# A change to a kernel

A Trainium2 kernel in raw Bass. Each change is traced through the code before it is run; then its result is given, and at the end why.

## The inputs

From the reference program:

~~~python
kernel_name = 'mk_adaln_d1_jaxref_r8_1d2f2d'
~~~

The reference program's inputs, by name, type and shape:

~~~text
L0_attn_tokens: float32 [32, 256, 128]
L0_attn_norm_w: float32 [128]
L0_attn_Wq: float32 [128, 1024]
L0_attn_Wkv: float32 [128, 2048]
L0_attn_Wout: float32 [1024, 128]
L0_attn_Wg: float32 [128, 16]
L0_ffn_Wg: float32 [128, 512]
L0_ffn_bg: float32 [512]
L0_ffn_Wu: float32 [128, 512]
L0_ffn_bu: float32 [512]
L0_ffn_Wd: float32 [512, 128]
L0_ffn_bd: float32 [128]
L0_ffn_Wq: float32 [128, 512]
L0_ffn_keys: float32 [4, 64, 2, 64]
L0_ffn_down_embed: float32 [512, 128]
L0_ffn_up_embed: float32 [512, 128]
L0_c: float32 [32, 128]
L0_wmod: float32 [128, 768]
~~~

## The kernel

This version passes the check below. Parts that the changes do not touch are left out, as marked.

~~~python
import concourse.bass as bass
from concourse import mybir
from contextlib import ExitStack
F32 = mybir.dt.float32
F32R = mybir.dt.float32r
ALU = mybir.AluOpType
ACT = mybir.ActivationFunctionType
AX_X = mybir.AxisListType.X
B, N, D = 32, 256, 128
P = 128
TB = N // P
H, DH = 16, 64
NP = H // 2
DI = H * DH
BLOCKS = TB * (TB + 1) // 2
SW = BLOCKS * P
F = 512
FC = F // P
NE = 512
EC = NE // P
RH, NK, KD, TK = 4, 64, 64, 8
NX = NE // NK
NCAND = 20
SCALE = float(DH) ** -0.5
GV = 2 * DI
VCUT = (0, 4, 10, H)
NV = len(VCUT) - 1
LN_EPS = 1e-5
RMS_EPS = 2.0 ** -23
MASKED = -1e30
LARGEST = 3e38
NW = 4
BANK = 512
NMOD = 7
SHARED = (1, 3, 5, 7)
SA, CA, GA, GD, GB, COL = range(NMOD - 1)
def program(nc, x, norm_w, Wq, Wkv, Wout, Wgate, fWg, fbg, fWu, fbu, fWd, fbd, fWq, keys,
            down, up, cond, wmod, out):
    ctx = ExitStack()
    with ctx:
        def sb(name, shape, dt=F32):
            return ctx.enter_context(nc.sbuf_tensor(name, shape, dt))
        def sem(name):
            return ctx.enter_context(nc.semaphore(name))
        ident = sb("ident", [P, P])
# ... lines 46 to 54 left out
        w_d = sb("w_d", [P, FC, D])
        w_up = sb("w_up", [P, EC, D])
        def parts(name, shape):
            return sb(name + "_high", shape, F32R), sb(name + "_low", shape, F32R)
# ... lines 59 to 77 left out
        mods_dram = nc.dram_tensor("mods_dram", [B, NMOD * D], F32, kind="Internal").ap()
# ... lines 79 to 95 left out
        qk = sb("qk", [P, 4, 2 * N])
# ... lines 97 to 110 left out
        h2T = parts("h2T", [P, N])
        sh = sb("sh", [P, TB, 2 * RH, NK])
        ex = sb("ex", [P, TB, 2 * RH, NK])
# ... lines 114 to 117 left out
        top8 = sb("top8", [P, TB, RH, TK])
        zz = sb("zz", [P, TB, RH])
        rz = sb("rz", [P, TB, RH])
        fsum = sb("fsum", [P, TB, RH, NX, NK])
        fexp = sb("fexp", [P, TB, RH, NE])
        junk = sb("junk", [P, NE])
        wsum = sb("wsum", [P, TB, NE])
        tot = sb("tot", [P, TB])
        u_sb = sb("u_sb", [P, FC, N])
        g_t = sb("g_t", [P, FC, N])
        d_t = sb("d_t", [P, TB, NE])
        eT = sb("eT", [P, TB, EC, P])
        yo = sb("yo", [P, TB, D])
        spare1 = fsum[:, :, :, :, :].rearrange("p k h i j -> p (k h i j)")
        w_qkv = spare1[:, 0:3 * DI + H]
        spare2 = fexp[:, :, :, :].rearrange("p k h e -> p (k h e)")
        w_g, w_u, w_down, w_sim = (spare2[:, n * F:(n + 1) * F] for n in range(4))
        pS = ctx.enter_context(nc.psum_tensor("pS", [P, 2, 2, BANK], F32))
        pW = [ctx.enter_context(nc.psum_tensor(f"pW{n}", [P, BANK], F32)) for n in range(NW)]
        load_c, load_wmod, load_bd, load_nw = sem("load_c"), sem("load_wmod"), sem("load_bd"), sem("load_nw")
        load_q, load_k, load_gv, load_keys = sem("load_q"), sem("load_k"), sem("load_gv"), sem("load_keys")
        load_down, load_w = sem("load_down"), sem("load_w")
        nwq_ready, qkv_high, qkv_low = sem("nwq_ready"), sem("qkv_high"), sem("qkv_low")
        const_pool, const_dve = sem("const_pool"), sem("const_dve")
        su_pe, su_act, su_dve = sem("su_pe"), sem("su_act"), sem("su_dve")
        mods_stored = sem("mods_stored")
        per = {}
        def ev(name, n):
            s = sem(name)
            per[name] = (s, n)
            return name
        def at(name, batch, k):
            return batch * per[name][1] + k
        def S(name):
            return per[name][0]
        x_loaded, res_loaded = ev("x_loaded", 16), ev("res_loaded", 16)
        col_loaded = ev("col_loaded", 16)
        modA_loaded, modB_loaded, modC_loaded = ev("modA_loaded", 16), ev("modB_loaded", 16), ev("modC_loaded", 16)
        out_stored = ev("out_stored", 16)
# ... lines 157 to 163 left out
        t_full, pT_ready = ev("t_full", NP), ev("pT_ready", NP)
        coef_ready = ev("coef_ready", NP)
        xT_high, h2T_high, h2T_mod = ev("xT_high", 1), ev("h2T_high", 1), ev("h2T_mod", 1)
# ... lines 167 to 169 left out
        top_d_ready, tops_ready = ev("top_d_ready", 1), ev("tops_ready", 1)
        cand_ready, rz_ready = ev("cand_ready", 1), ev("rz_ready", 1)
        f_ready = [ev(f"f{k}_ready", 1) for k in range(TB)]
# ... lines 173 to 178 left out
        eo_ready = [ev(f"eo{k}_ready", 1) for k in range(TB)]
        y_gated = ev("y_gated", 1)
        order = [("V", 0, 0), ("QK", 2, 0), ("QK", 3, 0), ("V", 3, 0), ("PV", 6, -1), ("GU", 1, -2),
                 ("PV", 7, -1), ("D", 0, -2), ("V", 1, 0), ("D", 1, -2), ("GU", 2, -2), ("op", 0, -1),
                 ("PV", 0, 0), ("PV", 1, 0), ("QK", 4, 0), ("GU", 3, -2), ("QK", 5, 0), ("V", 4, 0),
                 ("hT", 0, -1), ("PV", 2, 0), ("QK", 6, 0), ("V", 2, 0), ("sim", 0, -1), ("V", 5, 0),
                 ("QK", 7, 0), ("PV", 3, 0), ("sim", 1, -1), ("ET", 0, -2), ("PV", 4, 0), ("PV", 5, 0),
                 ("xT", 0, 1), ("ET", 1, -2), ("y", 0, -2), ("GU", 0, -1), ("QK", 0, 1), ("QK", 1, 1)]
        assert len(order) % NW == 0, len(order)
        bank_of, off_of, place, count = {}, {}, {}, {}
        for n, (name, k, off) in enumerate(order):
            key = (n % NW, off)
            bank_of[name, k], off_of[name, k] = n % NW, off
            place[name, k] = count.get(key, 0)
            count[key] = place[name, k] + 1
        work_full = {key: ev(f"work_full{key[0]}_{key[1] + 2}", n) for key, n in count.items()}
        work_free = {key: ev(f"work_free{key[0]}_{key[1] + 2}", n) for key, n in count.items()}
        class Work:
            def __init__(self, eng, i):
                self.eng, self.i = eng, i
            def live(self, off):
                return not isinstance(self.i, int) or 0 <= self.i + off < B
            def has(self, name, k=0):
                return self.live(off_of[name, k])
            def key(self, name, k):
                return bank_of[name, k], off_of[name, k]
            def batch(self, name, k=0):
                return self.i + off_of[name, k]
            def bank(self, name, k=0):
                return pW[bank_of[name, k]]
            def before(self, name, k):
                mine = [j for j in order if bank_of[j[0], j[1]] == bank_of[name, k]]
                n = [j[:2] for j in mine].index((name, k))
                for back in range(1, 4 * len(mine)):
                    turns, m = divmod(n - back, len(mine))
                    pn, pk, off = mine[m]
                    if self.live(turns + off):
                        return pn, pk, turns + off
                return None
            def wait_free(self, name, k=0, after=(), off=None):
                need = {}
                prev = self.before(name, k)
                for pn, pk, turn in [(*j, off) for j in after] + ([prev] if prev else []):
                    key = self.key(pn, pk)
                    need[key] = max(need.get(key, (turn, 0)), (turn, place[pn, pk] + 1))
                for key, (turn, n) in need.items():
                    e = work_free[key]
                    self.eng.wait_ge(S(e), at(e, self.i + turn, n))
            def filled(self, ins, name, k=0):
                ins.then_inc(S(work_full[self.key(name, k)]), 1)
            def wait_full(self, name, k=0, b=None):
                e = work_full[self.key(name, k)]
                self.eng.wait_ge(S(e), at(e, self.batch(name, k) if b is None else b, place[name, k] + 1))
            def release(self, ins, name, k=0):
                ins.then_inc(S(work_free[self.key(name, k)]), 1)
            def wait_released(self, name, k=0, b=None):
                e = work_free[self.key(name, k)]
                self.eng.wait_ge(S(e), at(e, self.batch(name, k) if b is None else b, place[name, k] + 1))
        def cols_of(k):
            return slice(k * P, (2 * k + 1) * P)
        def den(p):
            return pS[:, p % 2, :, SW:SW + TB]
        def run(eng, body, first=3, tail=1):
            for i in range(-1, first):
                body(i)
            with eng.Fori(first, B - tail) as i:
                body(i)
            for i in range(B - tail, B + 2):
                body(i)
        block = ctx.enter_context(nc.Block())
        @block.sync
        def _(sp):
            sp.dma_start(x_in[:, :, :], x[0:1].rearrange("o (k p) d -> p (o k) d", p=P)).then_inc(S(x_loaded), 16)
            sp.dma_start(nw[:, :], norm_w.rearrange("(d o) -> d o", o=1), allow_slow_non_contiguous=True).then_inc(load_nw, 16)
            for a in range(2):
                sp.dma_start(fwq_sb[:, :, a, :], fWq[:, a * RH * KD:(a + 1) * RH * KD].rearrange("d (h n) -> d h n", h=RH)).then_inc(load_keys, 16)
# ... lines 255 to 262 left out
            sp.dma_start(w_u[:, :], fWu).then_inc(load_w, 16)
            sp.dma_start(b_g[:, :], fbg.rearrange("(c p) -> p c", p=P), allow_slow_non_contiguous=True).then_inc(load_w, 16)
            sp.dma_start(b_u[:, :], fbu.rearrange("(c p) -> p c", p=P), allow_slow_non_contiguous=True).then_inc(load_w, 16)
            sp.dma_start(w_d[:, :, :], fWd.rearrange("(c p) n -> p c n", p=P)).then_inc(load_w, 16)
            sp.dma_start(w_up[:, :, :], up.rearrange("(c p) n -> p c n", p=P)).then_inc(load_w, 16)
            def load_modA(b):
                sp.dma_start(modA[:, :, :].rearrange("p m d -> p (m d)"),
                             mods_dram[bass.ds(b, 1), SA * D:(CA + 1) * D].broadcast_to([P, 2 * D])).then_inc(S(modA_loaded), 16)
            def body(i):
                w = Work(sp, i)
# ... lines 273 to 280 left out
                if w.live(0):
# ... lines 282 to 284 left out
                    if w.live(-1):
                        sp.wait_ge(S(h2T_high), at(h2T_high, i - 1, 1))
                    sp.dma_start(col[:, :], mods_dram[bass.ds(i, 1), COL * D:(COL + 2) * D].rearrange("o (d m) -> d (o m)", m=2)).then_inc(S(col_loaded), 16)
                if w.live(-2):
# ... lines 289 to 301 left out
        def _(pool):
# ... lines 303 to 323 left out
            def body(i):
                w = Work(pool, i)
                f, g = i - 1, i - 2
                def candidates():
                    if w.live(-2):
                        pool.wait_ge(S(tops_ready), at(tops_ready, g, 1))
                        kh = TB * RH
                        tx, ty = tops[:, 0], tops[:, 1]
                        c = cand[:, :, :, :].rearrange("p k h n -> p (k h) n")
                        nc.gpsimd.tensor_tensor(c[:, :, 0:8], ty, tx[:, :, 0:1].broadcast_to([P, kh, 8]), ALU.mult)
                        nc.gpsimd.tensor_tensor(c[:, :, 8:12], ty[:, :, 0:4], tx[:, :, 1:2].broadcast_to([P, kh, 4]), ALU.mult)
                        nc.gpsimd.tensor_tensor(c[:, :, 12:16].rearrange("p n (a b) -> p n a b", a=2),
                                                tx[:, :, 2:4].unsqueeze(3).broadcast_to([P, kh, 2, 2]),
                                                ty[:, :, 0:2].unsqueeze(2).broadcast_to([P, kh, 2, 2]), ALU.mult)
                        nc.gpsimd.tensor_tensor(c[:, :, 16:20], tx[:, :, 4:8], ty[:, :, 0:1].broadcast_to([P, kh, 4]),
                                                ALU.mult).then_inc(S(cand_ready), 1)
                def products(k):
                    if w.live(-2):
                        for h in range(RH):
                            ins = nc.gpsimd.tensor_tensor(
                                fsum[:, k, h], ex[:, k, h, 0:NX].unsqueeze(2).broadcast_to([P, NX, NK]),
                                ex[:, k, RH + h, :].unsqueeze(1).broadcast_to([P, NX, NK]), ALU.mult)
                        ins.then_inc(S(f_ready[k]), 1)
# ... lines 347 to 352 left out
                def add_heads(k):
                    if w.live(-2):
                        pool.wait_ge(S(pool_sum[k]), at(pool_sum[k], g, 1))
                        for h in range(0, RH, 2):
                            ins = nc.gpsimd.tensor_tensor(fexp[:, k, h, :], fexp[:, k, h, :], fexp[:, k, h + 1, :], ALU.add)
                        ins.then_inc(S(pool_sum[k]), 1)
                        pool.wait_ge(S(pool_sum[k]), at(pool_sum[k], g, 2))
                        nc.gpsimd.tensor_tensor(wsum[:, k, :], fexp[:, k, 0, :], fexp[:, k, 2, :], ALU.add).then_inc(S(wsum_ready[k]), 1)
                def fold(k):
                    if w.live(-2):
                        pool.wait_ge(S(tot_ready[k]), at(tot_ready[k], g, 1))
                        apart()
                        nc.gpsimd.tensor_scalar(wsum[:, k, NE - 1:NE], wsum[:, k, NE - 1:NE], tot[:, k:k + 1], float(RH),
                                                ALU.subtract, ALU.add).then_inc(S(pool_sum[k]), 1)
                        pool.wait_ge(S(pool_sum[k]), at(pool_sum[k], g, 3))
                        w.wait_released("D", k, g)
                        nc.gpsimd.tensor_tensor(d_t[:, k, :], d_t[:, k, :], wsum[:, k, :], ALU.mult).then_inc(S(eo_ready[k]), 1)
                def rstd1():
                    if w.live(1):
                        pool.wait_ge(S(rstd1_in), at(rstd1_in, i + 1, 1))
                        apart()
                        nc.gpsimd.tensor_scalar(ve1[:, :], mv1[:, :, 1], LN_EPS, None, ALU.add).then_inc(S(pool_chain1), 1)
                        pool.wait_ge(S(pool_chain1), at(pool_chain1, i + 1, 1))
                        nc.gpsimd.tensor_tensor(rs1[:, :], ve1[:, :], expo[:, :], ALU.pow).then_inc(S(rstd1_out), 1)
                def rms1():
                    if w.live(1):
                        pool.wait_ge(S(rstd1_in), at(rstd1_in, i + 1, 2))
                        apart()
                        nc.gpsimd.tensor_scalar(me1[:, :], ms1[:, :], 1.0 / D, RMS_EPS, ALU.mult, ALU.add).then_inc(S(pool_chain1), 1)
                        pool.wait_ge(S(pool_chain1), at(pool_chain1, i + 1, 2))
                        nc.gpsimd.tensor_tensor(rr1[:, :], me1[:, :], expo[:, :], ALU.pow).then_inc(S(rstd1_out), 1)
                def rstd2():
                    if w.live(-1):
                        pool.wait_ge(S(rstd2_in), at(rstd2_in, f, 1))
                        apart()
                        nc.gpsimd.tensor_scalar(ve2[:, :], mv2[:, :, 1], LN_EPS, None, ALU.add).then_inc(S(pool_chain2), 1)
                        pool.wait_ge(S(pool_chain2), at(pool_chain2, f, 1))
                        nc.gpsimd.tensor_tensor(rs2[:, :], ve2[:, :], expo[:, :], ALU.pow).then_inc(S(rstd2_out), 1)
                def add_bias():
                    if w.live(-2):
                        w.wait_released("op", 0, g)
                        pool.wait_ge(S(modB_loaded), at(modB_loaded, g, 16))
                        if w.live(-3):
                            w.wait_released("y", 0, g - 1)
                        nc.gpsimd.tensor_tensor(x2g[:, :, :], x2[:, :, :], modB[:, 1:2, :].broadcast_to([P, TB, D]),
                                                ALU.add).then_inc(S(x2g_ready), 1)
                candidates()
                products(0)
                products(1)
                weigh(0)
                add_bias()
                add_heads(0)
                fold(0)
                rstd2()
                weigh(1)
                rstd1()
                add_heads(1)
                rms1()
                fold(1)
# ... lines 412 to 415 left out
        def _(act):
            act.dma_start(c_sb[:, :], cond).then_inc(load_c, 16)
            act.dma_start(wmod_sb[:, :], wmod).then_inc(load_wmod, 16)
            act.dma_start(bd_sb[:, :], fbd.rearrange("(o d) -> o d", o=1).broadcast_to([B, D])).then_inc(load_bd, 16)
            act.wait_ge(load_c, 16)
            nc.scalar.activation(c_th[:, :], c_sb[:, :], ACT.Tanh, scale=0.5).then_inc(su_act, 1)
            def prepare():
                act.wait_ge(su_pe, 6)
                nc.scalar.copy(w_sim[:, 0:RH * NK], pS[:, 0, 0, 0:RH * NK])
                nc.scalar.copy(w_sim[:, RH * NK:2 * RH * NK], pS[:, 0, 1, 0:RH * NK]).then_inc(su_act, 1)
                act.wait_ge(load_gv, 32)
                nc.scalar.activation(s_qkv[0][:, GV:], w_qkv[:, GV:], ACT.Copy, scale=nw[:, 0:1]).then_inc(qkv_high, 1)
                act.wait_ge(su_pe, 7)
                nc.scalar.copy(w_down[:, :], pS[:, 1, 0, :]).then_inc(su_act, 1)
            def body(i):
                w = Work(act, i)
                f, g = i - 1, i - 2
                def evacuate(dst, src, name, k=0):
                    w.wait_full(name, k)
                    w.release(nc.scalar.copy(dst, src), name, k)
                def weighted(p):
                    if w.has("PV", p):
                        evacuate(aoT[:, p, :], w.bank("PV", p)[:, 0:N], "PV", p)
                def copy_transposes(p, off):
                    if w.live(off):
                        b = i + off
                        act.wait_ge(S(t_full), at(t_full, b, p + 1))
                        nc.scalar.copy(pT[:, p % 2], pS[:, p % 2, :, 0:SW]).then_inc(S(pT_ready), 1)
                def exp_scores(p):
                    if w.live(0):
                        act.wait_ge(S(max_ready), at(max_ready, i, p + 1))
                        for h in range(2):
                            for k in range(TB):
# ... lines 449 to 451 left out
                def scale_head(p):
                    if w.live(0):
                        act.wait_ge(S(coef_ready), at(coef_ready, i, p + 1))
                        for k in range(TB):
                            ins = nc.scalar.activation(p_sb[:, p % 2, 1, cols_of(k)], pS[:, p % 2, 1, cols_of(k)], ACT.Copy, scale=coef[:, p % 2, 1, k:k + 1])
                        ins.then_inc(S(p1_ready), 1)
                def queries(p):
                    if w.has("QK", p):
                        evacuate(qk[:, p % 4, :], w.bank("QK", p)[:, :], "QK", p)
                def values(n):
                    if w.has("V", n):
                        k, c = divmod(n, NV)
                        heads = slice(VCUT[c] * DH, VCUT[c + 1] * DH)
                        w.wait_full("V", n)
                        bank = w.bank("V", n)
                        first = 0
                        if c == 0:
                            first = H
                            if k == 0 and w.live(-1):
                                act.wait_ge(S(coef_ready), at(coef_ready, i - 1, NP))
                            nc.scalar.activation(g_th[:, k, :], bank[:, 0:H], ACT.Tanh, scale=0.5)
                        w.release(nc.scalar.copy(v[:, k, heads], bank[:, first:first + heads.stop - heads.start]), "V", n)
                def down_tanh(k):
                    if w.has("D", k):
                        w.wait_full("D", k)
                        nc.scalar.activation(d_t[:, k, :], w.bank("D", k)[:, :], ACT.Tanh, scale=0.5).then_inc(S(d_act), 1)
                def gate_up(c):
                    if w.has("GU", c):
                        w.wait_full("GU", c)
                        bank = w.bank("GU", c)
                        nc.scalar.activation(g_t[:, c, :], bank[:, 0:N], ACT.Tanh, bias=b_gh[:, c:c + 1], scale=0.5)
                        nc.scalar.activation(u_sb[:, c, :], bank[:, N:2 * N], ACT.Identity,
                                             bias=b_u[:, c:c + 1]).then_inc(S(gu_act), 1)
                def expert_exp(k):
                    if w.live(-1):
                        w.wait_released("sim", k)
                        nc.scalar.activation(ex[:, k].rearrange("p h n -> p (h n)"), sh[:, k].rearrange("p h n -> p (h n)"),
                                             ACT.Exp)
                        if k == TB - 1:
                            act.wait_ge(S(top_d_ready), at(top_d_ready, f, 1))
                            if w.live(-2):
                                act.wait_ge(S(cand_ready), at(cand_ready, g, 1))
                            nc.scalar.activation(tops[:, :, :, :].rearrange("p a h n -> p (a h n)"), top_d[:, :, :, :].rearrange("p a h n -> p (a h n)"),
                                                 ACT.Exp).then_inc(S(tops_ready), 1)
                def total(k):
                    if w.live(-2):
                        act.wait_ge(S(wsum_ready[k]), at(wsum_ready[k], g, 1))
                        nc.scalar.activation(junk[:, :], wsum[:, k, :], ACT.Copy, accum_out=tot[:, k:k + 1]).then_inc(S(tot_ready[k]), 1)
                def rms_scale():
                    if w.live(1):
                        act.wait_ge(S(rstd1_out), at(rstd1_out, i + 1, 2))
                        for k in range(TB):
                            ins = nc.scalar.activation(xr[:, k, :], h1[:, k, :], ACT.Copy, scale=rr1[:, k:k + 1])
                        ins.then_inc(S(xr_ready), 1)
                def experts(k):
                    if w.has("ET", k):
                        evacuate(eT[:, k].rearrange("p c t -> p (c t)"), w.bank("ET", k)[:, :], "ET", k)
                def modulate_h():
                    if w.has("hT"):
                        w.wait_full("hT")
                        act.wait_ge(S(col_loaded), at(col_loaded, f, 16))
                        o = w.bank("hT")[:, 0:N]
                        nc.scalar.activation(o, o, ACT.Identity, bias=col[:, 0:1], scale=col[:, 1:2]).then_inc(S(h2T_mod), 1)
                def high_part(high, parts, name):
                    if w.has(name):
                        if name == "hT":
                            act.wait_ge(S(h2T_mod), at(h2T_mod, f, 1))
                        else:
                            w.wait_full(name)
                        nc.scalar.copy(parts[0][:, :], w.bank(name)[:, 0:N]).then_inc(S(high), 1)
                copy_transposes(7, -1)
                queries(2)
                values(0)
                queries(3)
                exp_scores(0)
                weighted(6)
                values(3)
                gate_up(1)
                exp_scores(1)
                weighted(7)
                down_tanh(0)
                scale_head(1)
                copy_transposes(0, 0)
# ... lines 535 to 592 left out
        def _(dve):
# ... lines 594 to 681 left out
            def body(i):
# ... lines 683 to 716 left out
                def gated_down(k):
                    if w.has("D", k):
                        dve.wait_ge(S(d_act), at(d_act, w.batch("D", k), k + 1))
                        ins = nc.vector.scalar_tensor_tensor(out=d_t[:, k, :], in0=d_t[:, k, :], scalar=1.0, in1=w.bank("D", k)[:, :],
                                                             op0=ALU.add, op1=ALU.mult)
                        w.release(ins, "D", k)
                def bias_product(c):
                    if w.has("GU", c):
                        dve.wait_ge(S(gu_act), at(gu_act, w.batch("GU", c), c + 1))
                        nc.vector.scalar_tensor_tensor(out=w.bank("GU", c)[:, 0:N], in0=w.bank("GU", c)[:, 0:N], scalar=b_g[:, c:c + 1],
                                                       in1=u_sb[:, c, :], op0=ALU.add, op1=ALU.mult).then_inc(S(gu_prod), 1)
                def gate_product(c):
                    if w.has("GU", c):
                        dve.wait_ge(S(gu_prod), at(gu_prod, w.batch("GU", c), c + 1))
                        w.release(nc.vector.scalar_tensor_tensor(out=g_t[:, c, :], in0=g_t[:, c, :], scalar=1.0, in1=w.bank("GU", c)[:, 0:N],
                                                                 op0=ALU.add, op1=ALU.mult), "GU", c)
                def low_part(high, parts, name):
                    if w.has(name):
                        dve.wait_ge(S(high), at(high, w.batch(name), 1))
                        w.release(nc.vector.tensor_tensor(parts[1][:, :], w.bank(name)[:, 0:N], parts[0][:, :], ALU.subtract), name)
# ... lines 737 to 761 left out
                def ln2_modulate():
                    if w.live(-1):
                        dve.wait_ge(S(rstd2_out), at(rstd2_out, f, 1))
                        for k in range(TB):
                            ins = nc.vector.tensor_scalar(h2[:, k, :], x2[:, k, :], mv2[:, k, 0:1], rs2[:, k:k + 1], ALU.subtract, ALU.mult)
                        ins.then_inc(S(h2_ready), 1)
                def shift(k):
                    if w.has("sim", k):
                        w.wait_full("sim", k)
                        sim = w.bank("sim", k)[:, :].rearrange("p (a h n) -> p a h n", a=2, n=NK)
                        heads = slice(k * RH, (k + 1) * RH)
                        apart()
                        for a in range(2):
                            for h in range(RH):
                                ins = nc.vector.max(top_s[:, a, k * RH + h, :], sim[:, a, h, :])
                        link(ins, head_chain, f)
                        w.release(nc.vector.tensor_tensor(sh[:, k].rearrange("p (a h) n -> p a h n", a=2), sim,
                                                          top_s[:, :, heads, 0:1].broadcast_to([P, 2, RH, NK]), ALU.subtract), "sim", k)
                        if k == TB - 1:
                            nc.vector.tensor_tensor(top_d[:, :, :, :], top_s[:, :, :, :], top_s[:, :, :, 0:1].broadcast_to([P, 2, TB * RH, TK]),
                                                    ALU.subtract).then_inc(S(top_d_ready), 1)
                            done(head_chain)
                def thresholds():
                    if w.live(-2):
                        dve.wait_ge(S(cand_ready), at(cand_ready, g, 1))
                        apart()
                        for kk in range(TB):
                            for h in range(RH):
                                ins = nc.vector.max(top8[:, kk, h, :], cand[:, kk, h, :])
                        link(ins, tail_chain, g)
                        link(nc.vector.reduce_sum(zz[:, :, :], top8[:, :, :, :], AX_X), tail_chain, g)
                        nc.vector.reciprocal(rz[:, :, :], zz[:, :, :]).then_inc(S(rz_ready), 1)
                        done(tail_chain)
                def choose(k, half):
                    if w.live(-2):
                        if k == 0 and half == 0:
                            dve.wait_ge(S(rz_ready), at(rz_ready, g, 1))
                        dve.wait_ge(S(f_ready[k]), at(f_ready[k], g, 1))
                        for h in range(half * RH // 2, (half + 1) * RH // 2):
                            ins = nc.vector.tensor_scalar(fexp[:, k, h, :], fsum[:, k, h].rearrange("p i j -> p (i j)"),
                                                          top8[:, k, h, TK - 1:TK], rz[:, k, h:h + 1], ALU.is_ge, ALU.mult)
                        if half == 1:
                            ins.then_inc(S(masks_ready), 1)
                def finish():
                    if w.has("y"):
                        w.wait_full("y")
                        dve.wait_ge(S(modC_loaded), at(modC_loaded, g, 16))
                        o = w.bank("y")[:, 0:N].rearrange("p (k d) -> p k d", k=TB)
                        nc.vector.tensor_tensor(o, o, modC[:, 0:1, :].broadcast_to([P, TB, D]), ALU.mult).then_inc(S(y_gated), 1)
                        dve.wait_ge(S(y_gated), at(y_gated, g, 1))
                        dve.wait_ge(S(x2g_ready), at(x2g_ready, g, 1))
                        if w.live(-3):
                            dve.wait_ge(S(out_stored), at(out_stored, g, 0))
                        w.release(nc.vector.tensor_tensor(yo[:, :, :], o, x2g[:, :, :], ALU.add), "y")
                thresholds()
                row_max(0)
                choose(0, 0)
                choose(0, 1)
                row_max(1)
                normalise(0)
                bias_product(1)
                gate_product(1)
                normalise(1)
                gated_down(0)
                choose(1, 0)
                gated_down(1)
                row_max(2)
# ... lines 829 to 861 left out
        def _(pe):
            mm, tp = nc.tensor.matmul, nc.tensor.transpose
            pe.wait_ge(const_pool, 2)
            pe.wait_ge(su_dve, 2)
            tp(pW[0][:, 0:B], c_silu[:, :], ident[0:B, 0:B]).then_inc(su_pe, 1)
# ... lines 867 to 892 left out
            def mm3(o, lhs, rhs):
                mm(o, lhs[0], rhs[0], start=True, stop=False)
                mm(o, lhs[0], rhs[1], start=False, stop=False)
                return mm(o, lhs[1], rhs[0], start=False, stop=True)
            def cols(parts, lo, hi):
                return parts[0][:, lo:hi], parts[1][:, lo:hi]
            def body(i):
# ... lines 900 to 918 left out
                def project_v(n):
                    if w.has("V", n):
                        k, c = divmod(n, NV)
                        lo = GV + (H + VCUT[c] * DH if c else 0)
                        hi = GV + H + VCUT[c + 1] * DH
                        if isinstance(i, int) and i == 0:
                            pe.wait_ge(qkv_low, 3)
                        w.wait_free("V", n)
                        w.filled(mm3(w.bank("V", n)[:, 0:hi - lo], cols(xT, k * P, (k + 1) * P), cols(s_qkv, lo, hi)), "V", n)
# ... lines 928 to 940 left out
                def transpose_scores(p, off):
                    if w.live(off):
                        pe.wait_ge(S(p_ready), at(p_ready, i + off, p + 1))
                        if p in SHARED:
                            pe.wait_ge(S(p1_ready), at(p1_ready, i + off, SHARED.index(p) + 1))
                        for h in range(2):
                            for b in range(BLOCKS):
                                ins = tp(pS[:, p % 2, h, b * P:(b + 1) * P], p_sb[:, p % 2, h, b * P:(b + 1) * P], ident[:, :])
                        ins.then_inc(S(t_full), 1)
                def weigh_values(p):
                    if w.has("PV", p):
                        if 2 * p in VCUT:
                            for k in range(TB):
                                w.wait_released("V", k * NV + VCUT.index(2 * p))
                        pe.wait_ge(S(pT_ready), at(pT_ready, w.batch("PV", p), p + 1))
                        w.wait_free("PV", p)
                        bank = w.bank("PV", p)
                        for h in range(2):
                            hd = slice((2 * p + h) * DH, (2 * p + h + 1) * DH)
                            mm(bank[h * DH:(h + 1) * DH, 0:N], v[:, 0, hd], pT[:, p % 2, h, 0:2 * P],
                               start=True, stop=False, skip_group_check=True)
                        for h in range(2):
                            hd = slice((2 * p + h) * DH, (2 * p + h + 1) * DH)
                            ins = mm(bank[h * DH:(h + 1) * DH, P:N], v[:, 1, hd], pT[:, p % 2, h, 2 * P:3 * P],
                                     start=False, stop=True, skip_group_check=True)
                        w.filled(ins, "PV", p)
                def transpose_x():
                    if w.has("xT"):
                        pe.wait_ge(S(xr_ready), at(xr_ready, i + 1, 1))
                        transpose_rows("xT", xr)
                def transpose_h():
                    if w.has("hT"):
                        pe.wait_ge(S(h2_ready), at(h2_ready, f, 1))
                        if isinstance(i, int) and i == 1:
                            pe.wait_ge(const_pool, 4)
                        transpose_rows("hT", h2)
                def project_out():
                    if w.has("op"):
                        w.wait_released("PV", NP - 1, f)
                        if isinstance(i, int) and i == 1:
                            pe.wait_ge(const_dve, 1)
                        w.wait_free("op")
                        for k in range(TB):
# ... lines 984 to 986 left out
                        w.filled(ins, "op")
                def similarity(k):
                    if w.has("sim", k):
                        if k == 0:
                            w.wait_released("hT")
                        w.wait_free("sim", k)
                        w.filled(mm3(w.bank("sim", k)[:, :], cols(h2T, k * P, (k + 1) * P), cols(s_sim, 0, 2 * RH * NK)), "sim", k)
                def project_down(k):
                    if w.has("D", k):
                        w.wait_free("D", k)
                        w.filled(mm3(w.bank("D", k)[:, :], cols(h2T, k * P, (k + 1) * P), cols(s_down, 0, NE)), "D", k)
                def gate_up(c):
                    if w.has("GU", c):
                        w.wait_free("GU", c)
                        bank = w.bank("GU", c)
                        mm3(bank[:, 0:N], cols(s_g, c * P, (c + 1) * P), cols(h2T, 0, N))
                        w.filled(mm3(bank[:, N:2 * N], cols(s_u, c * P, (c + 1) * P), cols(h2T, 0, N)), "GU", c)
                def transpose_experts(k):
                    if w.has("ET", k):
                        pe.wait_ge(S(eo_ready[k]), at(eo_ready[k], g, 1))
                        w.wait_free("ET", k)
                        for c in range(EC):
                            ins = tp(w.bank("ET", k)[:, c * P:(c + 1) * P], d_t[:, k, c * P:(c + 1) * P], ident[:, :])
                        w.filled(ins, "ET", k)
                def project_ffn(k):
                    if w.has("y"):
                        if k == 0:
                            w.wait_free("y", 0, after=[("GU", c) for c in range(FC)], off=-2)
                        o = w.bank("y")[:, k * D:(k + 1) * D]
                        for c in range(FC):
                            mm(o, g_t[:, c, k * P:(k + 1) * P], w_d[:, c, :], start=c == 0, stop=False)
                        w.wait_released("ET", k)
                        for c in range(EC):
                            ins = mm(o, eT[:, k, c, :], w_up[:, c, :], start=False, stop=c == EC - 1)
                        if k == TB - 1:
                            w.filled(ins, "y")
                project_v(0)
                scores(0)
                transpose_scores(7, -1)
                project_qk(2)
                project_qk(3)
                project_v(3)
                scores(1)
                weigh_values(6)
                gate_up(1)
                weigh_values(7)
                project_down(0)
                project_v(1)
                transpose_scores(0, 0)
# ... lines 1036 to 1079 left out
_INS = ['L0_attn_tokens', 'L0_attn_norm_w', 'L0_attn_Wq', 'L0_attn_Wkv', 'L0_attn_Wout', 'L0_attn_Wg', 'L0_ffn_Wg',
        'L0_ffn_bg', 'L0_ffn_Wu', 'L0_ffn_bu', 'L0_ffn_Wd', 'L0_ffn_bd', 'L0_ffn_Wq', 'L0_ffn_keys', 'L0_ffn_down_embed',
        'L0_ffn_up_embed', 'L0_c', 'L0_wmod']
def kernel(**inputs):
# ... lines 1084 to 1089 left out
    for name in _INS:
        a = _np.ascontiguousarray(inputs[name])
        arrays[f"in_{name}"] = a
        args.append(nc.dram_tensor(f"in_{name}", a.shape, _mybir.dt.from_np(a.dtype), kind="ExternalInput").ap())
    out = nc.dram_tensor("out", (B, N, D), _mybir.dt.float32, kind="ExternalOutput").ap()
# ... lines 1095 to 1098 left out
~~~

## The check

Each version is built for the chip and then run in the instruction-level simulator with its race detector on. The run must end, and the outputs must be finite and agree with the reference within bounds. A version can fail by a data race, a semaphore race, a deadlock, NaN or inf, wrong values, a read of memory that it has not written, or a refusal by the build. The simulator fills memory that was never written with NaN and refuses most reads of bytes that still belong to an earlier tile. The race detector takes semaphore waits and drains, with what follows from them, as order. Queue order serves between TensorE's matmuls and transposes, except in the row-tile case below; on another engine it does not order a compute instruction's write after an earlier compute instruction's read, whatever the distance. It also counts as data races, when nothing orders them, two engines on one PSUM bank and 32-partition quadrant, reads included; two matmuls from different row tiles of one tiling mode into one bank and quadrant; and two Pool instructions in which different Q7 cores both read or both write the same 16 partitions, the cores being counted from each operand's start partition. A wait on an engine's compute instruction covers its earlier compute instructions. Most reads of SBUF or PSUM bytes last written under another tensor's name are refused, padding included.

## Change 1, to the kernel above

~~~diff
--- before.py
+++ after.py
@@ -127,6 +127,7 @@
         g_t = sb("g_t", [P, FC, N])
         d_t = sb("d_t", [P, TB, NE])
         eT = sb("eT", [P, TB, EC, P])
+        left = sb("left", [P, TB, RH])
         yo = sb("yo", [P, TB, D])
         spare1 = fsum[:, :, :, :, :].rearrange("p k h i j -> p (k h i j)")
         w_qkv = spare1[:, 0:3 * DI + H]
@@ -141,6 +142,13 @@
         const_pool, const_dve = sem("const_pool"), sem("const_dve")
         su_pe, su_act, su_dve = sem("su_pe"), sem("su_act"), sem("su_dve")
         mods_stored = sem("mods_stored")
+        pick_ready = [sem(f"pick{k}_ready") for k in range(TB)]
+        diag_ready = [sem(f"diag{k}_ready") for k in range(TB)]
+        turned_full = [sem(f"turned{k}_full") for k in range(TB)]
+        mixed_ready = [sem(f"mixed{k}_ready") for k in range(TB)]
+        product_link, fix_link = sem("product_link"), sem("fix_link")
+        drain_full = [sem(f"drain_full{n}") for n in range(NW)]
+        drain_free = [sem(f"drain_free{n}") for n in range(NW)]
         per = {}
         def ev(name, n):
             s = sem(name)
@@ -193,6 +201,14 @@
             count[key] = place[name, k] + 1
         work_full = {key: ev(f"work_full{key[0]}_{key[1] + 2}", n) for key, n in count.items()}
         work_free = {key: ev(f"work_free{key[0]}_{key[1] + 2}", n) for key, n in count.items()}
+        A, Z = B - 2, B - 1
+        drain = [("GU", 1, A, 2), ("PV", 6, Z, 3), ("PV", 7, Z, 0), ("D", 0, A, 1), ("op", 0, Z, 3), ("D", 1, A, 2), ("GU", 2, A, 0),
+                 ("GU", 3, A, 1), ("ET", 0, A, 2), ("hT", 0, Z, 3), ("sim", 0, Z, 0), ("sim", 1, Z, 2), ("ET", 1, A, 3), ("y", 0, A, 1),
+                 ("GU", 0, Z, 3), ("GU", 1, Z, 0), ("D", 0, Z, 2), ("D", 1, Z, 1), ("GU", 2, Z, 3), ("ET", 0, Z, 2), ("GU", 3, Z, 0),
+                 ("ET", 1, Z, 1), ("y", 0, Z, 3)]
+        drained = {}
+        for name, k, b, n in drain:
+            drained[name, k, b] = n, sum(1 for job in drained.values() if job[0] == n) + 1
         class Work:
             def __init__(self, eng, i):
                 self.eng, self.i = eng, i
@@ -204,8 +220,11 @@
                 return bank_of[name, k], off_of[name, k]
             def batch(self, name, k=0):
                 return self.i + off_of[name, k]
+            def drained(self, name, k, b):
+                return drained.get((name, k, b)) if isinstance(b, int) else None
             def bank(self, name, k=0):
-                return pW[bank_of[name, k]]
+                job = self.drained(name, k, self.batch(name, k))
+                return pW[job[0] if job else bank_of[name, k]]
             def before(self, name, k):
                 mine = [j for j in order if bank_of[j[0], j[1]] == bank_of[name, k]]
                 n = [j[:2] for j in mine].index((name, k))
@@ -216,6 +235,17 @@
                         return pn, pk, turns + off
                 return None
             def wait_free(self, name, k=0, after=(), off=None):
+                job = self.drained(name, k, self.batch(name, k))
+                if job:
+                    for pn, pk in after:
+                        self.wait_released(pn, pk, self.i + off)
+                    n, count_n = job
+                    if count_n > 1:
+                        self.eng.wait_ge(drain_free[n], count_n - 1)
+                    else:
+                        pn, pk, turn = [j for m, j in enumerate(order) if m % NW == n and j[2] <= 0][-1]
+                        self.wait_released(pn, pk, B - 1 + turn)
+                    return
                 need = {}
                 prev = self.before(name, k)
                 for pn, pk, turn in [(*j, off) for j in after] + ([prev] if prev else []):
@@ -225,19 +255,35 @@
                     e = work_free[key]
                     self.eng.wait_ge(S(e), at(e, self.i + turn, n))
             def filled(self, ins, name, k=0):
-                ins.then_inc(S(work_full[self.key(name, k)]), 1)
+                job = self.drained(name, k, self.batch(name, k))
+                ins.then_inc(drain_full[job[0]] if job else S(work_full[self.key(name, k)]), 1)
             def wait_full(self, name, k=0, b=None):
+                b = self.batch(name, k) if b is None else b
+                job = self.drained(name, k, b)
+                if job:
+                    self.eng.wait_ge(drain_full[job[0]], job[1])
+                    return
                 e = work_full[self.key(name, k)]
-                self.eng.wait_ge(S(e), at(e, self.batch(name, k) if b is None else b, place[name, k] + 1))
+                self.eng.wait_ge(S(e), at(e, b, place[name, k] + 1))
             def release(self, ins, name, k=0):
-                ins.then_inc(S(work_free[self.key(name, k)]), 1)
+                job = self.drained(name, k, self.batch(name, k))
+                ins.then_inc(drain_free[job[0]] if job else S(work_free[self.key(name, k)]), 1)
             def wait_released(self, name, k=0, b=None):
+                b = self.batch(name, k) if b is None else b
+                job = self.drained(name, k, b)
+                if job:
+                    self.eng.wait_ge(drain_free[job[0]], job[1])
+                    return
                 e = work_free[self.key(name, k)]
-                self.eng.wait_ge(S(e), at(e, self.batch(name, k) if b is None else b, place[name, k] + 1))
+                self.eng.wait_ge(S(e), at(e, b, place[name, k] + 1))
         def cols_of(k):
             return slice(k * P, (2 * k + 1) * P)
         def den(p):
             return pS[:, p % 2, :, SW:SW + TB]
+        def diag(b, k):
+            return qk[:, 2 * (b - A) + k, :].rearrange("p (h t) -> p h t", h=RH)
+        def turned(b, k):
+            return pS[:, b - A, k, :]
         def run(eng, body, first=3, tail=1):
             for i in range(-1, first):
                 body(i)
@@ -396,6 +442,20 @@
                             w.wait_released("y", 0, g - 1)
                         nc.gpsimd.tensor_tensor(x2g[:, :, :], x2[:, :, :], modB[:, 1:2, :].broadcast_to([P, TB, D]),
                                                 ALU.add).then_inc(S(x2g_ready), 1)
+                if isinstance(i, int) and i == B:
+                    add_bias()
+                    candidates()
+                    products(0)
+                    products(1)
+                    rstd2()
+                    return
+                if isinstance(i, int) and i > B:
+                    pool.wait_ge(S(rz_ready), at(rz_ready, A, 1))
+                    candidates()
+                    pool.wait_ge(pick_ready[1], RH)
+                    products(1)
+                    add_bias()
+                    return
                 candidates()
                 products(0)
                 products(1)
@@ -485,6 +545,8 @@
                 def expert_exp(k):
                     if w.live(-1):
                         w.wait_released("sim", k)
+                        if isinstance(i, int) and i == B:
+                            act.wait_ge(S(f_ready[k]), at(f_ready[k], g, 1))
                         nc.scalar.activation(ex[:, k].rearrange("p h n -> p (h n)"), sh[:, k].rearrange("p h n -> p (h n)"),
                                              ACT.Exp)
                         if k == TB - 1:
@@ -519,6 +581,41 @@
                         else:
                             w.wait_full(name)
                         nc.scalar.copy(parts[0][:, :], w.bank(name)[:, 0:N]).then_inc(S(high), 1)
+                def diagonals(k):
+                    act.wait_ge(S(rz_ready), at(rz_ready, g, 1))
+                    for h in range(RH):
+                        ins = nc.scalar.activation(diag(g, k)[:, h, :], ident[:, :], ACT.Copy, scale=rz[:, k, h:h + 1])
+                    ins.then_inc(diag_ready[k], 1)
+                if isinstance(i, int) and i == B:
+                    gate_up(1)
+                    copy_transposes(7, -1)
+                    weighted(6)
+                    weighted(7)
+                    diagonals(0)
+                    diagonals(1)
+                    down_tanh(0)
+                    down_tanh(1)
+                    gate_up(2)
+                    gate_up(3)
+                    experts(0)
+                    modulate_h()
+                    high_part(h2T_high, h2T, "hT")
+                    expert_exp(0)
+                    experts(1)
+                    expert_exp(1)
+                    gate_up(0)
+                    return
+                if isinstance(i, int) and i > B:
+                    gate_up(1)
+                    down_tanh(0)
+                    down_tanh(1)
+                    gate_up(2)
+                    diagonals(0)
+                    diagonals(1)
+                    experts(0)
+                    gate_up(3)
+                    experts(1)
+                    return
                 copy_transposes(7, -1)
                 queries(2)
                 values(0)
@@ -813,6 +910,88 @@
                         if w.live(-3):
                             dve.wait_ge(S(out_stored), at(out_stored, g, 0))
                         w.release(nc.vector.tensor_tensor(yo[:, :, :], o, x2g[:, :, :], ALU.add), "y")
+                def products(k):
+                    dve.wait_ge(S(tops_ready), at(tops_ready, g, 1))
+                    for h in range(RH):
+                        ins = nc.vector.tensor_tensor(fsum[:, k, h], ex[:, k, h, 0:NX].unsqueeze(2).broadcast_to([P, NX, NK]),
+                                                      ex[:, k, RH + h, :].unsqueeze(1).broadcast_to([P, NX, NK]), ALU.mult)
+                    ins.then_inc(product_link, 1)
+                    dve.wait_ge(product_link, 1)
+                def pick(k, h):
+                    if g == A or k == 1:
+                        dve.wait_ge(S(f_ready[k]), at(f_ready[k], g - Z + k if g == Z else g, 1))
+                    dve.wait_ge(S(rz_ready), at(rz_ready, g, 1))
+                    row = fsum[:, k, h].rearrange("p i j -> p (i j)")
+                    nc.vector.scalar_tensor_tensor(out=fexp[:, k, h, :], in0=row, scalar=top8[:, k, h, TK - 1:TK], in1=row,
+                                                   op0=ALU.is_ge, op1=ALU.mult, accum_out=left[:, k, h:h + 1]).then_inc(pick_ready[k], 1)
+                def rest_to_last(k):
+                    seen = (g - A) * (RH + 1)
+                    dve.wait_ge(pick_ready[k], seen + RH)
+                    nc.vector.tensor_tensor(left[:, k, :], zz[:, k, :], left[:, k, :], ALU.subtract).then_inc(fix_link, 1)
+                    dve.wait_ge(fix_link, (g - A) * TB + k + 1)
+                    last = fexp[:, k, :, NE - 1]
+                    nc.vector.tensor_tensor(last, last, left[:, k, :], ALU.add).then_inc(pick_ready[k], 1)
+                def mix(k):
+                    w.wait_released("ET", k)
+                    dve.wait_ge(turned_full[k], g - A + 1)
+                    o = eT[:, k].rearrange("p c t -> p (c t)")
+                    nc.vector.tensor_tensor(o, o, turned(g, k), ALU.mult).then_inc(mixed_ready[k], 1)
+                if isinstance(i, int) and i == B:
+                    bias_product(1)
+                    gate_product(1)
+                    thresholds()
+                    pick(0, 0)
+                    pick(0, 1)
+                    pick(0, 2)
+                    gated_down(0)
+                    pick(0, 3)
+                    rest_to_last(0)
+                    gated_down(1)
+                    pick(1, 0)
+                    ln2_stats()
+                    pick(1, 1)
+                    bias_product(2)
+                    gate_product(2)
+                    ln2_modulate()
+                    bias_product(3)
+                    gate_product(3)
+                    pick(1, 2)
+                    low_part(h2T_high, h2T, "hT")
+                    pick(1, 3)
+                    rest_to_last(1)
+                    mix(0)
+                    shift(0)
+                    shift(1)
+                    mix(1)
+                    finish()
+                    bias_product(0)
+                    gate_product(0)
+                    return
+                if isinstance(i, int) and i > B:
+                    products(0)
+                    bias_product(1)
+                    gate_product(1)
+                    gated_down(0)
+                    thresholds()
+                    pick(0, 0)
+                    pick(0, 1)
+                    pick(0, 2)
+                    pick(0, 3)
+                    rest_to_last(0)
+                    gated_down(1)
+                    pick(1, 0)
+                    pick(1, 1)
+                    pick(1, 2)
+                    pick(1, 3)
+                    rest_to_last(1)
+                    bias_product(2)
+                    gate_product(2)
+                    mix(0)
+                    bias_product(3)
+                    gate_product(3)
+                    mix(1)
+                    finish()
+                    return
                 thresholds()
                 row_max(0)
                 choose(0, 0)
@@ -1003,7 +1182,10 @@
                         w.filled(mm3(bank[:, N:2 * N], cols(s_u, c * P, (c + 1) * P), cols(h2T, 0, N)), "GU", c)
                 def transpose_experts(k):
                     if w.has("ET", k):
-                        pe.wait_ge(S(eo_ready[k]), at(eo_ready[k], g, 1))
+                        if isinstance(i, int) and i >= B:
+                            w.wait_released("D", k, g)
+                        else:
+                            pe.wait_ge(S(eo_ready[k]), at(eo_ready[k], g, 1))
                         w.wait_free("ET", k)
                         for c in range(EC):
                             ins = tp(w.bank("ET", k)[:, c * P:(c + 1) * P], d_t[:, k, c * P:(c + 1) * P], ident[:, :])
@@ -1020,6 +1202,70 @@
                             ins = mm(o, eT[:, k, c, :], w_up[:, c, :], start=False, stop=c == EC - 1)
                         if k == TB - 1:
                             w.filled(ins, "y")
+                def turn_weights(k):
+                    seen = (g - A) * (RH + 1)
+                    pe.wait_ge(S(pT_ready), at(pT_ready, Z, NP - 1 + g - A))
+                    pe.wait_ge(diag_ready[k], g - A + 1)
+                    o = turned(g, k)
+                    for h in range(RH):
+                        pe.wait_ge(pick_ready[k], seen + h + 1)
+                        for c in range(EC - 1):
+                            mm(o[:, c * P:(c + 1) * P], fexp[:, k, h, c * P:(c + 1) * P], diag(g, k)[:, h, :],
+                               start=h + c == 0, stop=h == RH - 1, skip_group_check=True)
+                    pe.wait_ge(pick_ready[k], seen + RH + 1)
+                    for h in range(RH):
+                        ins = mm(o[:, (EC - 1) * P:], fexp[:, k, h, (EC - 1) * P:], diag(g, k)[:, h, :],
+                                 start=False, stop=h == RH - 1, skip_group_check=True)
+                    ins.then_inc(turned_full[k], 1)
+                def project_gated():
+                    w.wait_free("y", 0, after=[("GU", c) for c in range(FC)], off=-2)
+                    for k in range(TB):
+                        o = w.bank("y")[:, k * D:(k + 1) * D]
+                        for c in range(FC):
+                            mm(o, g_t[:, c, k * P:(k + 1) * P], w_d[:, c, :], start=k + c == 0, stop=False, skip_group_check=True)
+                def project_up(k):
+                    pe.wait_ge(mixed_ready[k], g - A + 1)
+                    o = w.bank("y")[:, k * D:(k + 1) * D]
+                    for c in range(EC):
+                        ins = mm(o, eT[:, k, c, :], w_up[:, c, :], start=False, stop=c == EC - 1, skip_group_check=True)
+                    if k == TB - 1:
+                        w.filled(ins, "y")
+                if isinstance(i, int) and i == B:
+                    gate_up(1)
+                    transpose_scores(7, -1)
+                    weigh_values(6)
+                    weigh_values(7)
+                    project_down(0)
+                    project_out()
+                    project_down(1)
+                    gate_up(2)
+                    turn_weights(0)
+                    gate_up(3)
+                    transpose_experts(0)
+                    transpose_h()
+                    similarity(0)
+                    similarity(1)
+                    turn_weights(1)
+                    transpose_experts(1)
+                    project_gated()
+                    project_up(0)
+                    project_up(1)
+                    gate_up(0)
+                    return
+                if isinstance(i, int) and i > B:
+                    gate_up(1)
+                    project_down(0)
+                    project_down(1)
+                    gate_up(2)
+                    transpose_experts(0)
+                    turn_weights(0)
+                    gate_up(3)
+                    transpose_experts(1)
+                    turn_weights(1)
+                    project_gated()
+                    project_up(0)
+                    project_up(1)
+                    return
                 project_v(0)
                 scores(0)
                 transpose_scores(7, -1)
~~~

### Trace

1. Hunks in order.
- `left`: SBUF `[P, TB, RH]`, 32 bytes per partition.
- 18 semaphores: `pick_ready`, `diag_ready`, `turned_full`, `mixed_ready` (2 each), `product_link`, `fix_link`, `drain_full`, `drain_free` (4 each).
- `drain`/`drained`: a new bank table for batches A=30 and Z=31.
- `Work` methods: route those jobs to `drain_*`.
- `diag` aliases `qk` slots 0..3; `turned` aliases `pS[:, b-A, k]`.
- Pool: short bodies for i=32 and i>32.
- ACT: an added `f_ready` wait in `expert_exp`, `diagonals`, short bodies.
- DVE: `products`, `pick`, `rest_to_last`, `mix`, short bodies.
- PE: ET waits for D; `turn_weights`, `project_gated`, `project_up`, short bodies.

2. Does PE issue jobs in the table's order for each bank? At i=32 PE runs GU1(bank 2), PV6(3), PV7(0), D0(1), op(3), D1(2), GU2(0), GU3(1), ET0(2), hT(3), sim0(0), sim1(2), ET1(3), y(1), GU0(3). At i=33: GU1(0), D0(2), D1(1), GU2(3), ET0(2), GU3(0), ET1(1), y(3). Both match `drain`. Each fill waits for `drain_free[n] >= count_n - 1`, so the counts identify one job each.

3. First use of each bank: the last entry with `j[2] <= 0` is index 32 (y, turn -2) for bank 0, 33 (GU0, -1) for bank 1, 26 (sim1, -1) for bank 2 and 31 (ET1, -2) for bank 3. The batches are 29, 30, 30, 29, none in `drained`, so `work_free` is used and has been incremented at i=31. The off-1 jobs after them are dead at i=31.

4. Does a cycle appear at i=32? PE D1 needs GU1's release by DVE `gate_product(1)`, the second DVE step. GU3 needs D0's release, issued after `pick(0, 2)`, which needs `f_ready[0]` from Pool; Pool's `add_bias` needs only y of 29 and op of 30. `turn_weights(0)` needs five `pick_ready[0]`, with `rest_to_last(0)` ahead of `gated_down(1)`. ET0 then needs D1's release, which follows directly. hT needs `ln2_modulate`, fed by Pool `rstd2` after `products(1)`. sim1 needs ET0 released by ACT `experts(0)`, before `modulate_h`. y on bank 1 needs GU3's release. No cycle in the printed lines. The SP body, `link`, `done`, `ln2_stats` and `apart` are partly or wholly left out and are not judged.

5. `turned(A, k)` lies in `pS[:, 0, k]`, last used by head pair 6. `pe.wait_ge(S(pT_ready), at(pT_ready, Z, NP - 1 + g - A))` asks for seven copies of batch 31, hence pair 6 copied out. For Z it asks for eight, pair 7. The one `start` at h=c=0 clears the whole bank's bits; the Trainium skill's PSUM page says the later non-`first_mm` matmuls overwrite where the bit is clear and add where set. The last chunk, columns 384:512, begins with start=False on clear bits, so it overwrites for h=0 and adds afterwards. Sound.

6. `project_gated` uses one start for the y bank, at k+c=0; k=1 columns find clear bits. `project_up` continues both halves. Sound by the same rule.

7. Values: `pick` leaves the chosen products in `fexp` with sum `left`; `rest_to_last` adds zz-left to column 511; the diagonal of `rz` scales. The head total is zz*rz = 1, matching `fold`'s `RH - tot` correction. `pick_ready[k]` gains 5 per batch: `seen` is 0 then 5. `fix_link` targets are 1, 2, 3, 4 in issue order.

8. Reuse of `fexp`, `left`, `rz`, `eT` between A and Z: DVE `mix(k)` at i=32 waits for `turned_full[k] >= 1`, which PE raises after `diag_ready[k]` and all five `pick_ready[k]`. That covers PE's reads of `fexp` and ACT's reads of `rz`. ACT's rewriting of `eT` waits for ET of batch Z, issued by PE after y of A. `d_t` is closed by D's fill following ET's transposes on PE. `diag` of A uses `qk` slots 0, 1, after ACT `weighted(7)` has waited on PE past the scores; Z uses 2, 3.

9. `fsum` at i=33, k=0. DVE itself writes it: `products(0)` waits for `tops_ready` of 31, then `product_link >= 1`. The earlier reads by `pick(0, h)` of A were covered by `rest_to_last(0)`'s wait. The skipped `f_ready[0]` wait is justified, the writer being DVE with its own link.

10. `fsum` at i=33, k=1. Pool writes it: `pool.wait_ge(pick_ready[1], RH)` then `products(1)`, whose last instruction raises `f_ready[1]`. The count after batch b is b+1, so batch 31's write brings it from 31 to 32. The reader waits with `at(f_ready[k], g - Z + k if g == Z else g, 1)`. With g=31, Z=31, k=1 the batch argument is 31-31+1 = 1, and `at` returns 1*1 + 1 = 2. Required is 32. The count already reached 2 after batch 1, and `at` shows these counts are never reset. At i=32 the argument is g=30 and the wait is 31, correct.

11. Does another line order Pool's batch-31 `products(1)` before DVE's `pick(1, 0)`? `S(rz_ready)` of 31 is raised by DVE `thresholds`, which waits for `cand_ready` of 31. Pool raises that in `candidates()`, before `products(1)`; it covers only earlier Pool work. `gated_down(1)` waits for `d_act`, and ACT at i=33 waits on PE fills and `rz_ready`, never on Pool's product. `rest_to_last(0)` uses DVE semaphores only. `x2g_ready` follows `products(1)` on Pool but is awaited only in `finish()`, after all picks. Nothing closes it.

12. The accesses: Pool writes `fsum[:, 1, h]`, four tensor_tensors of 512 elements, while DVE `pick(1, h)` reads the same bytes as `in0` and `in1`. The two are unordered on every schedule. The wait itself is not met by competing increments; it is merely met too early, so the fault is in the data. If DVE were ahead, batch 30's finite products would be read, so NaN is not the expected sign.

13. Remaining places. Pool's `candidates` at i=33 overwrites `cand` after `rz_ready` of A, closed. ACT's `ex[:, 1]` rewrite at i=32 waits for `f_ready[1]` of 30, closed. `u_sb` and `g_t` reuse is closed by bank releases and PE order.

14. Weighing: the bank table, accumulation flags and buffer reuse hold in the printed lines. The one fault found is the threshold 2 in place of 32 at i=33, k=1, leaving Pool's write and DVE's read of `fsum[:, 1]` without order. The forecast is a data race reported by the detector.

Verdict before the run: it fails with a data race (chance of passing: 4 in 100).

### Result

The version failed with a data race.

~~~text
RaceCondition: Single-core race (core 0)
READ(fsum) without proper synchronization with prior op WRITE(fsum) which is Pool instruction #1158, but this READ is only synchronized with Pool instructions through #1157.
Prior Instruction I-493 :  PL TensorTensor wait:S[pick1_ready]>=4 out=[dt.float32@fsum_set+2048:[[4096, 128], [1, 512]]] in=[dt.float32@ex_set+512:[[1024, 128], [1, 8], [0, 64]], dt.float32@ex_set+768:[[1024, 128], [0, 8], [1, 64]]] op=AluOpType.mult 
Current Instruction I-2711 : DVE TensorScalarPtr wait:S[rz_ready]>=32 out=[dt.float32@fexp_set+2048:[[4096, 128], [1, 512]], dt.float32@left_set+4:[[8, 128], [1, 1]]] in=[dt.float32@fsum_set+2048:[[4096, 128], [1, 512]], dt.float32@top8_set+39:[[64, 128], [1, 1]], dt.float32@fsum_set+2048:[[4096, 128], [1, 512]]] op0=AluOpType.is_ge reverse0=False op1=AluOpType.mult reverse1=False apply_transpose=False is_tensor_scalar_addr=False is_scalar_tensor_tensor=True is_tensor_tensor_scan=False negate_second_output=False  update:S[pick1_ready]++1
~~~

## Trying a fix

Step 10 names the fault: the READ at `fsum_set+2048` is `pick(1, 0)` of batch 31, and the WRITE is Pool's `products(1)`, #1158. Waiting for 2 admits it early. The repair needs `at(f_ready[k], g, 1)`, giving 32; `f_ready[0]` stays unawaited there.

~~~diff
--- before.py
+++ after.py
@@ -920,5 +920,5 @@
                 def pick(k, h):
                     if g == A or k == 1:
-                        dve.wait_ge(S(f_ready[k]), at(f_ready[k], g - Z + k if g == Z else g, 1))
+                        dve.wait_ge(S(f_ready[k]), at(f_ready[k], g, 1))
                     dve.wait_ge(S(rz_ready), at(rz_ready, g, 1))
                     row = fsum[:, k, h].rearrange("p i j -> p (i j)")
~~~

The wait becomes 32, the count that only batch 31's Pool product completes, so all four writes precede the picks. Pool's `products(1)` needs `tops_ready`, `rz_ready` of batch 30 and four `pick_ready[1]`, all raised by work before DVE's batch-31 picks, so no cycle appears in the printed lines. Batch 30 still waits for 31. The remaining risk is a second fault in the drain that this race hid, perhaps resting on omitted lines. Chance of passing: 90 in 100.

The patched version passed the check.

The run confirms that with 32 awaited the batch-31 picks race no more, and that no deadlock or second fault shows in the simulator; the patched version was not run on a chip. The patch cures the fault. It takes back no part of the change: the one increment after Pool's four products makes `pick(1, 0)` wait for all four, as in batch 30.

## Why change 1 failed

The deciding rule, from the check's account of order: a wait orders a read after another engine's compute write only if its threshold cannot be reached without the increment of that write, of a later compute instruction of the writing engine, or of work ordered after one of these. Before the change, `choose` gave this order with `at(f_ready[k], g, 1)` in every batch. The architecture page of the Trainium skill calls unsynchronised access by two engines a real hazard, so a chip could use batch 30's products, or a mixture; not run.

The trace in hindsight. The forecast in the trace was right, by the right cause. Step 10 decided it and step 11 excluded the other orders; both hold.

Step 2 is false in "Each fill waits for `drain_free[n] >= count_n - 1`": the first fill on each bank waits for `work_free`, as step 3 has it. Step 4 is false in "needs only y of 29 and op of 30": `add_bias` also waits for `modB_loaded` of batch 30. Its no-cycle claim also set aside the left-out SP body, `ln2_stats` and helpers. The pass bears out, for the simulator, what the trace concluded on the bank table, the accumulation flags and buffer reuse. The trace named no second fault, and the run showed none.

To carry over. For a wait on a running count, compute the threshold for each batch that has its own code or index, and compare it with the count already reached before that batch's write; a batch index that is too small is met early and causes no deadlock.
